# A change to a kernel

A Trainium2 kernel in raw Bass. Each change is traced through the code before it is run; then its result is given, and at the end why.

## The inputs

From the reference program:

~~~python
kernel_name = 'mk_xattn_ffn_d1_seqx_r8_0e5efb'
~~~

The reference program's inputs, by name, type and shape:

~~~text
x: float32 [16, 128, 256]
ctx_2048: float32 [16, 128, 256]
mask_Bx1x2048_fk1: float32 [16, 1, 256]
L0_xattn_Wq: float32 [128, 128]
L0_xattn_bq: float32 [128]
L0_xattn_Wk: float32 [128, 128]
L0_xattn_bk: float32 [128]
L0_xattn_Wv: float32 [128, 128]
L0_xattn_bv: float32 [128]
L0_ffn_w_norm: float32 [256]
L0_ffn_w_gv: float32 [2048, 256]
L0_ffn_w_out: float32 [256, 1024]
~~~

## The kernel

This version passes the check below. Parts that the changes do not touch are left out, as marked.

~~~python
from contextlib import ExitStack
import concourse.bass as bass
from concourse import mybir
F32 = mybir.dt.float32
BF16 = mybir.dt.bfloat16
ALU = mybir.AluOpType
ACT = mybir.ActivationFunctionType
AX = mybir.AxisListType
P = 128
HEADS = 16
HD = 8
STRIPS = 4
SLOTS = HEADS // STRIPS
NEG = 1000000.0
EPS = 1e-5
QB = 127.0
ROUND = 12582912.0
DEPTH = 4
PRODUCT_ROWS = 6 * HD
MASK_ROWS = 6
MAX_ROW = 96
# ... lines 22 to 27 left out
GATE_BANK, VALUE_BANK, UT_BANK, HT_BANK, OUT_BANK = 0, 2, 4, 5, 6
def build(nc, x, ctx_in, mask, wq, bq, wk, bk, wv, bv, w_norm, w_gv, w_out, out):
    B, C, T = x.shape
    D = T
    HID = w_out.shape[1]
    TB = T // P
    GCH = w_gv.shape[0] // P
    OCH = w_out.shape[0] // P
# ... lines 36 to 41 stand in the diff
    scratch_parts = nc.dram_tensor("scratch_parts", [DEPTH, 6, P, T], BF16, kind="Internal").ap()
    scratch_mask = nc.dram_tensor("scratch_mask", [B, 2 * MASK_ROWS, T], BF16, kind="Internal").ap()
    with ExitStack() as ctx:
        def sb(name, shape, dt=F32, stack=ctx):
            return stack.enter_context(nc.sbuf_tensor(name, shape, dt))
        def sem(name):
            return ctx.enter_context(nc.semaphore(name))
        X = sb("X", [P, B, T])
        maskB = sb("maskB", [P, B, T])
        wnB = sb("wnB", [P, D])
        ident = sb("ident", [P, P])
        identb = sb("identb", [P, P], BF16)
        ones = sb("ones", [P, P])
        roundb = sb("roundb", [P, 1])
        slot_rows = sb("slot_rows", [P, 2])
        stats = sb("stats", [P, B, 6])
        mean = sb("mean", [P, B])
        var = sb("var", [P, B])
        var_eps = sb("var_eps", [P, B])
        inv_var = sb("inv_var", [P, B])
        root = sb("root", [P, B])
        newton = sb("newton", [P, B])
        rstd = sb("rstd", [P, B])
        rms = sb("rms", [P, B])
# ... lines 66 to 71 stand in the diff
        wmean = sb("wmean", [P, 2])
        winv = sb("winv", [P, 2])
        half_swg = sb("half_swg", [P, 1])
        swo_q = sb("swo_q", [P, 1])
        attn = ExitStack()
        with attn:
            def sba(name, shape, dt=F32):
                return sb(name, shape, dt, attn)
            qstk = sba("qstk", [P, DEPTH, HEADS, T], BF16)
            kstk = sba("kstk", [P, DEPTH, HEADS, T], BF16)
            vpad = sba("vpad", [P, DEPTH, TB, PAD_V])
            ctxr = sba("ctxr", [P, DEPTH, T])
            parts = sba("parts", [P, 2, 6, T], BF16)
# ... lines 85 to 99 left out
            mask16 = sba("mask16", [B, T])
            mrest = sba("mrest", [B, 3, T])
            mrows = sba("mrows", [B, 2 * MASK_ROWS, T], BF16)
            smT = sba("smT", [P, B, TB])
            with ExitStack() as setup:
                wraw = sb("wraw", [P, GCH * D], F32, setup)
                qraw = sb("qraw", [P, GCH * D], BF16, setup)
            probs = sba("probs", [P, 2 * STRIPS, TB * T])
            xl = sba("xl", [P, 2, T])
            qkf = sba("qkf", [P, 2, 2, T])
            rest_tile = sba("rest", [P, 2, T])
        ffn = ExitStack()
# ... lines 112 to 132 stand in the diff
        ld_m = [sem(f"ld_m{c}") for c in range(XC)]
        ld_c = [sem(f"ld_c{c}") for c in range(DEPTH)]
        ld_gv = sem("ld_gv")
        ld_wo = sem("ld_wo")
        ld_wn = sem("ld_wn")
# ... lines 138 to 142 left out
        act_root = sem("act_root")
        root_in = sem("root_in")
# ... lines 145 to 171 left out
        s_ST = sem("scoresT_ready")
        s_exp = sem("probs_ready")
        s_PV = sem("pv_done")
        s_Oe = sem("o_evacuated")
        s_shuf = sem("den_spread")
        s_mer = sem("slots_merged")
# ... lines 178 to 201 stand in the diff
        def bank(k, n=512, lo=0):
            return ps[:, k, lo:lo + n]
        block = ctx.enter_context(nc.Block())
        def batch(rnd, r):
# ... lines 206 to 211 stand in the diff
            for n, w in enumerate((wq, wk, wv)):
                sp.dma_start(wqkv[:, n, :], w).then_inc(ld_w, 16)
            for n, b_ in enumerate((bq, bk)):
                sp.dma_start(brow[0:1, n, :], b_.rearrange("(o c) -> o c", o=1)).then_inc(ld_w, 16)
            sp.dma_start(bvB[:], bv.rearrange("(o c) -> o c", o=1).to_broadcast([P, P])).then_inc(ld_w, 16)
            for c in range(XC):
                sp.dma_start(X[:, c * BC:(c + 1) * BC, :],
                             x[c * BC:(c + 1) * BC].rearrange("b c t -> c b t")).then_inc(ld_x[c], 16)
# ... lines 220 to 222 left out
            for c in range(XC):
                sp.dma_start(maskB[:, c * BC:(c + 1) * BC, :],
                             mask[c * BC:(c + 1) * BC].rearrange("b o t -> o b t").to_broadcast([P, BC, T])
                             ).then_inc(ld_m[c], 16)
            sp.dma_start(wnB[:], w_norm.rearrange("(o c) -> o c", o=1).to_broadcast([P, D])).then_inc(ld_wn, 16)
            sp.wait_ge(wq_set, 1)
            sp.dma_start(wraw[:, 0:OCH * HID], w_out.rearrange("(g p) d -> p g d", p=P)).then_inc(ld_wo, 16)
# ... lines 230 to 240 left out
            def load_masks_and_keys(rnd, r):
                buf = r % DEPTH
                b = batch(rnd, r)
                if not (isinstance(rnd, int) and b < DEPTH):
                    sp.wait_ge(s_ST, HEADS * (b - 3) + 1)
                for n, stk in enumerate((qstk, kstk)):
                    rows = scratch_mask[b, n * MASK_ROWS:(n + 1) * MASK_ROWS, :]
                    sp.dma_start(stk[PRODUCT_ROWS:PRODUCT_ROWS + MASK_ROWS, buf],
                                 rows.unsqueeze(1).to_broadcast([MASK_ROWS, HEADS, T])).then_inc(s_stk[buf], 16)
# ... lines 250 to 253 left out
            def load_rows(stk, buf, lo, keep):
                src = scratch_parts[buf].rearrange("a (d g) t -> a d (g t)", d=HD)
                rows = stk[:, buf].rearrange("p g t -> p (g t)")
                at = 0
                for n in (3, 2, 1):
                    first = lo if keep else lo + 3 - n
                    sp.dma_start(rows[at:at + n * HD, :],
                                 src[first:first + n].rearrange("a d x -> (a d) x")).then_inc(s_stk[buf], 16)
                    at += n * HD
            def load_max(rnd, r, h):
                sp.wait_ge(s_mTe, 2 * batch(rnd, r) + h + 1)
                for part in range(2):
                    dst = qstk[MAX_ROW + part:MAX_ROW + part + 1, r % DEPTH, 8 * h:8 * h + 8, :]
                    sp.dma_start(dst.rearrange("p g (k t) -> p (g k) t", k=TB),
                                 mTs[HEADS * part:HEADS * (part + 1), h, :]).then_inc(s_mrow[r % DEPTH][h], 16)
# ... lines 269 to 302 left out
            def store(b, par):
                sp.wait_ge(f_o, b + 1)
                sp.dma_start(out[b], fin[:, par, :]).then_inc(f_st[par], 16)
# ... lines 306 to 310 left out
            for c in range(2):
                sp.wait_ge(f_st[c], 16 * (B // 2))
        @block.gpsimd
        def _(pool):
# ... lines 315 to 319 left out
            nc.gpsimd.memset(att[:], 0.0).then_inc(s_x1, 1)
            pool.wait_ge(s_x1, 1)
            nc.gpsimd.memset(roundb[:], ROUND).then_inc(pool_set, 1)
# ... lines 323 to 341 left out
            def rest(rnd, r):
# ... lines 343 to 345 left out
                nc.gpsimd.tensor_tensor(rest_tile[:], qkf[:, r % 2], parts[:, r % 2, 0::5, :],
                                        ALU.subtract).then_inc(s_r1, 1)
            def low(rnd, r):
                pool.wait_ge(s_mid, batch(rnd, r) + 1)
                nc.gpsimd.tensor_tensor(parts[:, r % 2, 2:4, :], rest_tile[:], parts[:, r % 2, 1::3, :],
                                        ALU.subtract).then_inc(s_lo, 1)
            def pad_v(rnd, r):
# ... lines 353 to 356 left out
                for k in range(TB):
                    diag = vpad[:, r % DEPTH, k].rearrange("p (q c) -> p q c", c=SLOT_STEP)[:, :, 0:P] \
                        .rearrange("p q (j e) -> p q j e", e=32)[:, :, :, 0:HD]
                    nc.gpsimd.tensor_tensor(
                        diag, vtmp[:, k].rearrange("p (j q d) -> p q j d", j=STRIPS, q=SLOTS),
                        smT[:, b, k:k + 1].unsqueeze(2).unsqueeze(3).to_broadcast([P, SLOTS, STRIPS, HD]),
                        ALU.mult).then_inc(s_va, 1)
            def merge_slots(rnd, r):
                b = batch(rnd, r)
                pool.wait_ge(s_Oe, b + 1)
                nc.gpsimd.tensor_tensor(num[:, 0, :], num[:, 0, :], num[:, 1, :], ALU.add).then_inc(s_mer, 1)
                pool.wait_ge(s_shuf, 2 * (b + 1))
                nc.gpsimd.tensor_tensor(den[:, 0, :], den[:, 0, :], den[:, 1, :], ALU.add).then_inc(s_mer, 1)
            def add_attention(rnd, r):
                b = batch(rnd, r)
                pool.wait_ge(s_rec, b + 1)
                nc.gpsimd.tensor_tensor(att[:], num[:, 0, :], rden[:], ALU.mult).then_inc(s_at, 1)
                pool.wait_ge(s_at, 2 * b + 1)
                nc.gpsimd.tensor_tensor(att[:], att[:], maskB[:, b, :], ALU.mult).then_inc(s_at, 1)
                pool.wait_ge(s_at, 2 * b + 2)
                nc.gpsimd.tensor_tensor(X[:, b, :], X[:, b, :], att[:], ALU.add).then_inc(s_x1, 1)
            def iteration(rnd, r, first=False, ahead=True):
                if not first:
                    merge_slots(rnd, r - 1)
                if ahead:
                    rest(rnd, r + 3)
# ... lines 383 to 390 stand in the diff
                low(0, b)
            iteration(0, 0, first=True)
            with pool.Fori(0, 3) as rnd:
                for r in range(DEPTH):
                    iteration(rnd, r + 1)
            for r in range(1, DEPTH):
# ... lines 397 to 413 stand in the diff
            nc.scalar.activation(root[:], inv_var[:], ACT.Sqrt).then_inc(act_root, 1)
            def exponential(rnd, r, g):
                b = batch(rnd, r)
                act.wait_ge(s_ST, HEADS * b + g + 1)
                q, j = divmod(g, STRIPS)
                if j == 0 and not (isinstance(rnd, int) and b == 0 and q < 2):
                    act.wait_ge(s_PV, SLOTS * b + q - 1)
                nc.scalar.activation(probs[:, (q % 2) * STRIPS + j, :], bank(ST_BANK + g % 2),
                                     ACT.Exp).then_inc(s_exp, 1)
            def evacuate_o(rnd, r):
                b = batch(rnd, r)
                act.wait_ge(s_PV, SLOTS * (b + 1))
                act.wait_ge(s_x1, b + 1)
                nc.scalar.activation(oraw[:], bank(O_BANK).rearrange("p (a t) -> p a t", a=2), ACT.Copy)
                for region in range(2):
                    last = nc.scalar.activation(num[:, region, :], bank(O_BANK, T, region * T), ACT.Copy,
                                                scale=slot_rows[:, region:region + 1])
                last.then_inc(s_Oe, 1)
            def high(rnd, r):
# ... lines 433 to 436 left out
                nc.scalar.activation(parts[:, r % 2, 0::5, :], qkf[:, r % 2], ACT.Copy).then_inc(s_hi, 1)
            def middle(rnd, r):
                act.wait_ge(s_r1, batch(rnd, r) + 1)
                nc.scalar.activation(parts[:, r % 2, 1::3, :], rest_tile[:], ACT.Copy).then_inc(s_mid, 1)
            def iteration(rnd, r, first=False, ahead=True):
                for n in range(HEADS // 2):
# ... lines 443 to 446 left out
                    if ahead and n == 4:
                        high(rnd, r + 3)
                    if ahead and n == 6:
# ... lines 450 to 454 left out
            iteration(0, 0, first=True)
            with act.Fori(0, 3) as rnd:
                for r in range(DEPTH):
                    iteration(rnd, r + 1)
# ... lines 459 to 481 stand in the diff
                nc.scalar.activation(res[:, par, :], X[:, b, :], ACT.Identity, scale=resid_scale[:, bass.ds(b, 1)],
# ... lines 483 to 509 stand in the diff
            def link(ins):
# ... lines 511 to 540 stand in the diff
                    wT[:, n].rearrange("p (d q j) -> p d q j", d=HD, q=SLOTS),
                    bank(0, P, n * P).rearrange("p (j q d) -> p d q j", j=STRIPS, q=SLOTS),
                    HD ** -0.5 if n == 0 else 1.0, None, ALU.mult)
                nc.vector.tensor_scalar(
                    bperm[0:1, n].rearrange("p (d q j) -> p d q j", d=HD, q=SLOTS),
                    brow[0:1, n].rearrange("p (j q d) -> p d q j", j=STRIPS, q=SLOTS),
                    HD ** -0.5 if n == 0 else 1.0, None, ALU.mult).then_inc(bias_set, 1)
            link(nc.vector.tensor_copy(wT[:, 2], bank(0, P, 2 * P)))
            dve.wait_ge(pe_set, 2)
            for k in range(TB):
                link(nc.vector.tensor_copy(smT[:, :, k], bank(1, B, k * B)))
            nc.vector.tensor_copy(mrest[:, 0], mask16[:])
            link(nc.vector.tensor_scalar(mrest[:, 1], mask16[:], NEG, -NEG, ALU.mult, ALU.add))
            for n in range(2):
                row = n * MASK_ROWS
                first, second, third = ((0, 1, 2), (3, 4), (5,)) if n == 0 else ((0, 3, 5), (1, 4), (2,))
# ... lines 557 to 566 left out
            for n, (loaded, cols) in enumerate(((ld_gv, GCH * D), (ld_wo, OCH * HID))):
# ... lines 568 to 570 left out
                nc.vector.tensor_reduce(wsum[:, n:n + 1], wraw[:, 0:cols], AX.X, ALU.add,
                                        apply_absolute_value=True).then_inc(wsum_set, 1)
# ... lines 573 to 582 left out
                for g in range(4 if n == 0 else 2):
                    dve.wait_ge(wt_set, 4 * n + g + 1)
                    dst = wgvT[:, g // 2, (g % 2) * 1024:(g % 2 + 1) * 1024] if n == 0 else \
                        woT[:, 4 * g:4 * g + 4, :].rearrange("p k d -> p (k d)")
                    nc.vector.tensor_copy(dst, bank(4 + g % 2).bitcast(BF16)).then_inc(wt_out, 1)
            nc.vector.tensor_scalar(half_swg[:], wmean[:, 0:1], 0.5, None, ALU.mult)
            link(nc.vector.tensor_scalar(swo_q[:], wmean[:, 1:2], 1.0 / QB, None, ALU.mult))
            def normalise(rnd, r):
# ... lines 591 to 593 left out
                nc.vector.tensor_scalar(xl[:, r % 2, :], X[:, b, :], mean[:, bass.ds(b, 1)], rstd[:, bass.ds(b, 1)],
                                        ALU.subtract, ALU.mult).then_inc(s_xl, 1)
            def evacuate_qk(rnd, r):
# ... lines 597 to 600 left out
                for n in range(2):
                    nc.vector.scalar_tensor_tensor(out=qkf[:, r % 2, n, :], in0=bank(MISC, T, n * T),
                                                   scalar=bcol[:, n:n + 1], in1=maskB[:, b, :],
                                                   op0=ALU.add, op1=ALU.mult).then_inc(s_qkf, 1)
            def evacuate_v(rnd, r):
# ... lines 606 to 609 left out
                nc.vector.tensor_tensor(vtmp[:], bank(MISC, TB * P).rearrange("p (k c) -> p k c", k=TB),
                                        bvB[:].unsqueeze(1).to_broadcast([P, TB, P]), ALU.add).then_inc(s_vt, 1)
            def maxima(rnd, r, u):
                dve.wait_ge(s_S, 8 * batch(rnd, r) + u + 1)
                src = ps[:, S_BANK + 2 * (u % 2):S_BANK + 2 * (u % 2) + 2, :]
                nc.vector.tensor_reduce(mneg[:, r % 2, 4 * u:4 * u + 4], src.rearrange("p h (k s) -> p (h k) s", k=TB),
                                        AX.X, ALU.max, negate=True).then_inc(s_max, 1)
            def split_maxima(rnd, r, h):
# ... lines 618 to 622 left out
                nc.vector.tensor_tensor(m2[:, r % 2, h, 1, :], half, m2[:, r % 2, h, 0, :],
                                        ALU.subtract).then_inc(s_m2, 1)
            def evacuate_mT(rnd, r, h):
                b = batch(rnd, r)
                dve.wait_ge(s_mT, 2 * b + h + 1)
                if not (isinstance(rnd, int) and b == 0):
                    dve.wait_ge(s_mrow[(r - 1) % DEPTH][h], 32 * (uses(rnd, r - 1) + 1))
                nc.vector.tensor_copy(mTs[:, h, :], bank(MISC, P // 2)[0:2 * HEADS].bitcast(BF16)).then_inc(s_mTe, 1)
# ... lines 631 to 633 left out
            def invert_denominators(rnd, r):
                b = batch(rnd, r)
                dve.wait_ge(s_mer, 2 * (b + 1))
                dve.wait_ge(s_x1, b + 1)
                nc.vector.reciprocal(rden[:], den[:, 0, :]).then_inc(s_rec, 1)
            def iteration(rnd, r, first=False, ahead=True, last=False):
                if ahead:
                    normalise(rnd, r + 3)
                if not last:
                    maxima(rnd, r + 1, 0)
                    maxima(rnd, r + 1, 1)
                evacuate_mT(rnd, r, 1)
                if not first:
                    dve.wait_ge(s_Oe, batch(rnd, r - 1) + 1)
                if not last:
                    maxima(rnd, r + 1, 2)
                if not first:
                    spread_denominators(rnd, r - 1)
                if not last:
                    maxima(rnd, r + 1, 3)
                    split_maxima(rnd, r + 1, 0)
                if ahead:
# ... lines 656 to 666 stand in the diff
                if not last:
                    maxima(rnd, r + 1, 7)
                    split_maxima(rnd, r + 1, 1)
            for c in range(XC):
# ... lines 671 to 675 left out
            for u in range(8):
                maxima(0, 0, u)
                if u == 3:
                    split_maxima(0, 0, 0)
            evacuate_mT(0, 0, 0)
            split_maxima(0, 0, 1)
            iteration(0, 0, first=True)
            with dve.Fori(0, 3) as rnd:
                for r in range(DEPTH):
                    iteration(rnd, r + 1)
# ... lines 686 to 792 stand in the diff
            pe.wait_ge(pool_set, 5)
            for n in range(3):
                last = nc.tensor.transpose(bank(0, P, n * P), wqkv[:, n, :], ident[:])
            last.then_inc(pe_set, 1)
            for k in range(TB):
                last = nc.tensor.transpose(bank(1, B, k * B), mask16[:, k * P:(k + 1) * P], ident[0:B, 0:B])
            last.then_inc(pe_set, 1)
            pe.wait_ge(bias_set, 2)
            for n in range(2):
                last = nc.tensor.matmul(bank(2, 1, n), bperm[0:1, n, :], ones[0:1, 0:1], start=True, stop=True)
            last.then_inc(pe_set, 1)
            for n in range(2):
                pe.wait_ge(wsum_set, n + 1)
                nc.tensor.matmul(bank(3, 1, n), ones[:], wsum[:, n:n + 1], start=True, stop=True).then_inc(pe_set, 1)
                pe.wait_ge(wq_set, n + 1)
                for g in range(4 if n == 0 else 2):
                    if n or g >= 2:
                        pe.wait_ge(wt_out, 4 * n + g - 1)
                    dst = bank(4 + g % 2).bitcast(BF16).rearrange("p (c t) -> p c t", t=P)
                    for c in range(8):
                        at = ((8 * (g % 2) + c) * KCH + g // 2) * P if n == 0 else ((c % 2) * HCH + 4 * g + c // 2) * P
# ... lines 814 to 848 left out
            def scores_transposed(rnd, r, g):
# ... lines 850 to 852 left out
                if not (isinstance(rnd, int) and b == 0 and g < 2):
                    pe.wait_ge(s_exp, HEADS * b + g - 1)
# ... lines 855 to 858 left out
                last.then_inc(s_ST, 1)
            def values(rnd, r, q):
                b = batch(rnd, r)
                pe.wait_ge(s_exp, HEADS * b + STRIPS * (q + 1))
# ... lines 863 to 901 left out
            for g in range(HEADS):
                scores(0, 0, g)
            transpose_maxima(0, 0, 0, s_vt, 3)
            iteration(0, 0, first=True)
            with pe.Fori(0, 3) as rnd:
                for r in range(DEPTH):
                    iteration(rnd, r + 1)
            iteration(3, 1, ahead=False)
            iteration(3, 2, ahead=False)
            iteration(3, 3, ahead=False, last=True)
# ... lines 912 to 935 stand in the diff
                    last = nc.tensor.transpose(dst[:, k, :], uq[:, par, k * P:(k + 1) * P], identb[:])
# ... lines 937 to 965 stand in the diff
    import numpy as _np
    import concourse.bacc as _bacc
    from concourse import mybir as _mybir
    from concourse.bass_utils import run_bass_kernel_spmd as _run
# ... lines 970 to 980 left out
~~~

## The check

Each version is built for the chip and then run in the instruction-level simulator with its race detector on. The run must end, and the outputs must be finite and agree with the reference within bounds. A version can fail by a data race, a semaphore race, a deadlock, NaN or inf, wrong values, a read of memory that it has not written, or a refusal by the build. The simulator fills memory that was never written with NaN and refuses most reads of bytes that still belong to an earlier tile.

## Change 1, to the kernel above

~~~diff
--- before.py
+++ after.py
@@ -36,6 +36,7 @@
     HCH = HID // P
     KCH = D // P
     HALF = HID // 2
+    EARLY = B - 2
     XC = 4
     BC = B // XC
     assert C == P and T == 2 * P and B == 16 and HALF == 512
@@ -66,6 +67,12 @@
         scale1 = sb("scale1", [P, B])
         resid_scale = sb("resid_scale", [P, B])
         resid_bias = sb("resid_bias", [P, B])
+        hmax = sb("hmax", [P, B])
+        hstep = sb("hstep", [P, B])
+        hinv = sb("hinv", [P, B])
+        gate_scale = sb("gate_scale", [P, B])
+        u_scale = sb("u_scale", [P, B])
+        u_scale_q = sb("u_scale_q", [P, B])
         wgvT = sb("wgvT", [P, KCH, 2 * HID], BF16)
         woT = sb("woT", [P, HCH, D], BF16)
         wsum = sb("wsum", [P, 2])
@@ -112,21 +119,22 @@
         with ffn:
             def sbf(name, shape, dt=F32):
                 return sb(name, shape, dt, ffn)
-            hu = sbf("hu", [P, D])
-            hn = sbf("hn", [P, 2, D])
+            hn = sbf("hn", [P, B, D])
             hr = sbf("hr", [P, D])
             hq = sbf("hq", [P, 2, D], BF16)
             hT = sbf("hT", [P, 2, KCH, P], BF16)
-            th = sbf("th", [P, 2, HALF])
+            th = sbf("th", [P, 2, 2, HALF])
             w1 = sbf("w1", [P, 2, HALF])
+            value1 = sbf("value1", [P, HALF])
             wu = sbf("wu", [P, 2, HID])
             ur = sbf("ur", [P, 2, HID])
             uq = sbf("uq", [P, 2, HID], BF16)
             uT = sbf("uT", [P, 2, HCH, P], BF16)
             res = sbf("res", [P, 2, D])
+            oscaled = sbf("oscaled", [P, 2, D])
             fin = sbf("fin", [P, 2, D])
-            sc = sbf("sc", [P, 2, 10])
-        AM, A3, QS, CH, FF, WM, AU, RA, QSU, CO = range(10)
+            sc = sbf("sc", [P, 2, 6])
+        WM, AU, RA, QSU, CO, GS = range(6)
         ps = ctx.enter_context(nc.psum_tensor("ps", [P, 8, 512], F32))
         ld_w = sem("ld_w")
         ld_x = [sem(f"ld_x{c}") for c in range(XC)]
@@ -178,24 +186,26 @@
         s_rec = sem("rden_ready")
         s_at = sem("att_scaled")
         s_x1 = sem("x1_ready")
-        f_stat = sem("ffn_scales_ready")
-        f_u = sem("ffn_centred")
-        f_hn = sem("ffn_normed")
         f_hr = sem("ffn_hrounding")
         f_hq = sem("ffn_hq_ready")
         f_hT = sem("ffn_hT_ready")
         f_hTe = sem("ffn_hT_evacuated")
-        f_gv = sem("ffn_gv_ready")
+        f_g = sem("ffn_gate_ready")
+        f_v = sem("ffn_value_ready")
         f_th = sem("ffn_tanh_ready")
         f_w1 = sem("ffn_gated")
-        f_w = sem("ffn_u_ready")
+        f_vc = sem("ffn_value1_copied")
+        f_w0 = sem("ffn_u_first_half")
+        f_wv = sem("ffn_u_second_half")
         f_chain = sem("ffn_scalar_steps")
         f_sc = sem("ffn_uscale_ready")
+        f_co = sem("ffn_outscale_ready")
         f_t = sem("ffn_u_rounding")
         f_qu = sem("ffn_uq_ready")
         f_uT = sem("ffn_uT_ready")
         f_uTe = sem("ffn_uT_evacuated")
         f_out = sem("ffn_out_ready")
+        f_os = sem("ffn_out_scaled")
         f_res = sem("ffn_residual_ready")
         f_o = sem("ffn_fin_ready")
         f_st = [sem(f"ffn_stored{c}") for c in range(2)]
@@ -206,6 +216,18 @@
             return rnd * DEPTH + r
         def uses(rnd, r):
             return rnd + r // DEPTH
+        def from_batch(n, b):
+            return not (isinstance(b, int) and b < n)
+        def ffn_steps(engine, step):
+            for b in range(3):
+                step(b, b % 2)
+            with engine.Fori(1, B // 2 - 2) as pair:
+                step(pair * 2 + 1, 1)
+                step(pair * 2 + 2, 0)
+            for b in range(B - 3, B):
+                step(b, b % 2)
+        def upto(n, b):
+            return not (isinstance(b, int) and b > n)
         @block.sync
         def _(sp):
             sp.dma_start(mask16[:], mask.rearrange("b o t -> b (o t)")).then_inc(ld_w, 16)
@@ -383,8 +405,8 @@
                 if not first:
                     add_attention(rnd, r - 1)
                 if ahead:
+                    low(rnd, r + 3)
                     pad_v(rnd, r + 3)
-                    low(rnd, r + 3)
             for b in range(3):
                 rest(0, b)
                 pad_v(0, b)
@@ -397,17 +419,22 @@
                 iteration(3, r, ahead=False)
             merge_slots(3, 3)
             add_attention(3, 3)
-            def norm_weight(b, par):
-                pool.wait_ge(f_u, b + 1)
-                if not (isinstance(b, int) and b < 2):
-                    pool.wait_ge(f_hq, b - 1)
-                nc.gpsimd.tensor_tensor(hn[:, par, :], hu[:], wnB[:], ALU.mult).then_inc(f_hn, 1)
-            pool.wait_ge(ld_wn, 16)
-            norm_weight(0, 0)
-            norm_weight(1, 1)
-            with pool.Fori(1, 8) as pair:
-                norm_weight(pair * 2, 0)
-                norm_weight(pair * 2 + 1, 1)
+            def second_half(b, par):
+                pool.wait_ge(f_w1, 2 * b + 2)
+                pool.wait_ge(f_vc, b + 1)
+                nc.gpsimd.tensor_tensor(wu[:, par, HALF:HID], w1[:, 1, :], value1[:], ALU.mult).then_inc(f_wv, 1)
+            def finish(b, par):
+                pool.wait_ge(f_res, b + 1)
+                pool.wait_ge(f_os, b + 1)
+                if from_batch(2, b):
+                    pool.wait_ge(f_st[par], 8 * (b - par))
+                nc.gpsimd.tensor_tensor(fin[:, par, :], oscaled[:, par, :], res[:, par, :], ALU.add).then_inc(f_o, 1)
+            def step(b, par):
+                second_half(b, par)
+                if from_batch(1, b):
+                    finish(b - 1, 1 - par)
+            ffn_steps(pool, step)
+            finish(B - 1, 1)
         @block.scalar
         def _(act):
             act.wait_ge(root_in, 1)
@@ -459,23 +486,32 @@
             for r in range(1, DEPTH):
                 iteration(3, r, ahead=False)
             evacuate_o(3, 3)
-            act.wait_ge(root_in, 2)
-            nc.scalar.activation(root[:], inv_var[:], ACT.Sqrt).then_inc(act_root, 1)
-            act.wait_ge(root_in, 3)
-            nc.scalar.activation(root[:], inv_var[:], ACT.Sqrt).then_inc(act_root, 1)
-            def tanh_gate(b, par, hf):
-                act.wait_ge(f_gv, 2 * b + hf + 1)
-                act.wait_ge(f_hq, b + 1)
-                if not (isinstance(b, int) and b == 0):
-                    act.wait_ge(f_w1, 2 * (b - 1) + hf + 1)
-                nc.scalar.activation(th[:, hf, :], bank(GATE_BANK + hf), ACT.Tanh,
-                                     scale=sc[:, par, CH:CH + 1]).then_inc(f_th, 1)
+            def square_roots(n):
+                for m in (n, n + 1):
+                    act.wait_ge(root_in, m)
+                    nc.scalar.activation(root[:], inv_var[:], ACT.Sqrt).then_inc(act_root, 1)
+            def tanh_gate(b, par):
+                for hf in range(2):
+                    act.wait_ge(f_g, 2 * b + hf + 1)
+                    if from_batch(2, b):
+                        act.wait_ge(f_w1, 2 * (b - 2) + hf + 1)
+                    nc.scalar.activation(th[:, par, hf, :], bank(GATE_BANK + hf), ACT.Tanh,
+                                         scale=sc[:, par, GS:GS + 1]).then_inc(f_th, 1)
+            def copy_value1(b):
+                act.wait_ge(f_v, 2 * b + 1)
+                if from_batch(1, b):
+                    act.wait_ge(f_wv, b)
+                nc.scalar.activation(value1[:], bank(VALUE_BANK + 1), ACT.Copy).then_inc(f_vc, 1)
             def evacuate_hT(b, par):
                 act.wait_ge(f_hT, b + 1)
+                if from_batch(2, b):
+                    act.wait_ge(f_v, 2 * (b - 1))
                 nc.scalar.activation(hT[:, par], bank(HT_BANK, KCH * P // 2).bitcast(BF16)
                                      .rearrange("p (k t) -> p k t", k=KCH), ACT.Copy).then_inc(f_hTe, 1)
             def evacuate_uT(b, par):
                 act.wait_ge(f_uT, b + 1)
+                if from_batch(2, b):
+                    act.wait_ge(f_out, b - 1)
                 nc.scalar.activation(uT[:, par], bank(UT_BANK).bitcast(BF16)
                                      .rearrange("p (k t) -> p k t", k=HCH), ACT.Copy).then_inc(f_uTe, 1)
             def residual(b, par):
@@ -483,27 +519,39 @@
                                      bias=resid_bias[:, bass.ds(b, 1)]).then_inc(f_res, 1)
             def round_u(b, par):
                 act.wait_ge(f_sc, b + 1)
+                if from_batch(2, b):
+                    act.wait_ge(f_qu, b - 1)
                 nc.scalar.activation(ur[:, par, :], wu[:, par, :], ACT.Identity, scale=sc[:, par, QSU:QSU + 1],
                                      bias=roundb[:, 0:1]).then_inc(f_t, 1)
-            def ffn_iteration(b, par, first=False, last=False):
-                tanh_gate(b, par, 0)
-                tanh_gate(b, par, 1)
-                if not last:
-                    evacuate_hT(b + 1, 1 - par)
-                if not first:
+            def scale_output(b, par):
+                act.wait_ge(f_out, b + 1)
+                act.wait_ge(f_co, b + 1)
+                if from_batch(2, b):
+                    act.wait_ge(f_o, b - 1)
+                nc.scalar.activation(oscaled[:, par, :], bank(OUT_BANK, D), ACT.Copy,
+                                     scale=sc[:, par, CO:CO + 1]).then_inc(f_os, 1)
+            def step(b, par):
+                copy_value1(b)
+                if from_batch(1, b):
                     evacuate_uT(b - 1, 1 - par)
+                if upto(B - 2, b):
+                    tanh_gate(b + 1, 1 - par)
                 round_u(b, par)
+                if from_batch(2, b):
+                    act.wait_ge(f_o, b - 1)
+                if upto(B - 3, b):
+                    evacuate_hT(b + 2, par)
                 residual(b, par)
-            act.wait_ge(f_stat, 1)
+                if from_batch(1, b):
+                    scale_output(b - 1, 1 - par)
+            square_roots(2)
             evacuate_hT(0, 0)
-            ffn_iteration(0, 0, first=True)
-            ffn_iteration(1, 1)
-            ffn_iteration(2, 0)
-            with act.Fori(1, 7) as pair:
-                ffn_iteration(pair * 2 + 1, 1)
-                ffn_iteration(pair * 2 + 2, 0)
-            ffn_iteration(15, 1, last=True)
-            evacuate_uT(15, 1)
+            square_roots(4)
+            evacuate_hT(1, 1)
+            tanh_gate(0, 0)
+            ffn_steps(act, step)
+            evacuate_uT(B - 1, 1)
+            scale_output(B - 1, 1)
         @block.vector
         def _(dve):
             steps = [0]
@@ -511,30 +559,31 @@
                 steps[0] += 1
                 ins.then_inc(dve_step, 1)
                 dve.wait_ge(dve_step, steps[0])
-            def moments():
-                link(nc.vector.tensor_tensor(mean[:], stats[:, :, 1], stats[:, :, 4], ALU.add))
-                link(nc.vector.tensor_scalar(mean[:], mean[:], 0.5, None, ALU.mult))
-                link(nc.vector.tensor_tensor(newton[:], stats[:, :, 1], stats[:, :, 4], ALU.subtract))
-                link(nc.vector.tensor_tensor(newton[:], newton[:], newton[:], ALU.mult))
-                link(nc.vector.tensor_tensor(var[:], stats[:, :, 2], stats[:, :, 5], ALU.add))
-                link(nc.vector.tensor_scalar(newton[:], newton[:], 0.25, None, ALU.mult))
-                link(nc.vector.scalar_tensor_tensor(out=var[:], in0=var[:], scalar=1.0 / T, in1=newton[:],
-                                                    op0=ALU.mult, op1=ALU.add))
-            def rsqrt(dst, n):
-                nc.vector.reciprocal(inv_var[:], var_eps[:]).then_inc(root_in, 1)
+            def moments(lo, hi):
+                for b in range(lo, hi):
+                    last = nc.vector.bn_stats(stats[:, b, :], X[:, b, :])
+                link(last)
+                m, n, v = mean[:, lo:hi], newton[:, lo:hi], var[:, lo:hi]
+                link(nc.vector.tensor_tensor(m, stats[:, lo:hi, 1], stats[:, lo:hi, 4], ALU.add))
+                nc.vector.tensor_scalar(m, m, 0.5, None, ALU.mult)
+                link(nc.vector.tensor_tensor(n, stats[:, lo:hi, 1], stats[:, lo:hi, 4], ALU.subtract))
+                link(nc.vector.tensor_tensor(n, n, n, ALU.mult))
+                nc.vector.tensor_tensor(v, stats[:, lo:hi, 2], stats[:, lo:hi, 5], ALU.add)
+                link(nc.vector.tensor_scalar(n, n, 0.25, None, ALU.mult))
+                link(nc.vector.scalar_tensor_tensor(out=v, in0=v, scalar=1.0 / T, in1=n, op0=ALU.mult, op1=ALU.add))
+            def rsqrt(dst, lo, hi, n):
+                nc.vector.reciprocal(inv_var[:, lo:hi], var_eps[:, lo:hi]).then_inc(root_in, 1)
                 dve.wait_ge(act_root, n)
-                link(nc.vector.tensor_tensor(newton[:], var_eps[:], root[:], ALU.mult))
-                link(nc.vector.tensor_tensor(newton[:], newton[:], root[:], ALU.mult))
-                link(nc.vector.tensor_scalar(newton[:], newton[:], -0.5, 1.5, ALU.mult, ALU.add))
-                link(nc.vector.tensor_tensor(dst[:], newton[:], root[:], ALU.mult))
+                v, y, w = var_eps[:, lo:hi], root[:, lo:hi], newton[:, lo:hi]
+                link(nc.vector.tensor_tensor(w, v, y, ALU.mult))
+                link(nc.vector.tensor_tensor(w, w, y, ALU.mult))
+                link(nc.vector.tensor_scalar(w, w, -0.5, 1.5, ALU.mult, ALU.add))
+                link(nc.vector.tensor_tensor(dst[:, lo:hi], w, y, ALU.mult))
             for c in range(XC):
                 dve.wait_ge(ld_x[c], 16)
-                for b in range(c * BC, (c + 1) * BC):
-                    last = nc.vector.bn_stats(stats[:, b, :], X[:, b, :])
-            link(last)
-            moments()
+            moments(0, B)
             link(nc.vector.tensor_scalar(var_eps[:], var[:], EPS, None, ALU.add))
-            rsqrt(rstd, 1)
+            rsqrt(rstd, 0, B, 1)
             dve.wait_ge(pe_set, 1)
             for n in range(2):
                 nc.vector.tensor_scalar(
@@ -656,11 +705,11 @@
                     evacuate_qk(rnd, r + 3)
                 if not last:
                     maxima(rnd, r + 1, 4)
+                    maxima(rnd, r + 1, 5)
+                    evacuate_mT(rnd, r + 1, 0)
                 if not first:
                     invert_denominators(rnd, r - 1)
                 if not last:
-                    maxima(rnd, r + 1, 5)
-                    evacuate_mT(rnd, r + 1, 0)
                     maxima(rnd, r + 1, 6)
                 if ahead:
                     evacuate_v(rnd, r + 3)
@@ -686,107 +735,111 @@
             iteration(3, 1, ahead=False)
             iteration(3, 2, ahead=False)
             iteration(3, 3, ahead=False, last=True)
+            def centre_and_weigh(lo, hi):
+                for b in range(lo, hi):
+                    last = nc.vector.scalar_tensor_tensor(out=hn[:, b, :], in0=X[:, b, :], scalar=mean[:, b:b + 1],
+                                                          in1=wnB[:], op0=ALU.subtract, op1=ALU.mult)
+                link(last)
+            def magnitudes(lo, hi):
+                for b in range(lo, hi):
+                    last = nc.vector.tensor_reduce(hmax[:, b:b + 1], hn[:, b, :], AX.X, ALU.max,
+                                                   apply_absolute_value=True)
+                link(last)
+            def scales(lo, hi, n):
+                c = slice(lo, hi)
+                link(nc.vector.tensor_scalar(var_eps[:, c], var[:, c], EPS, None, ALU.add))
+                rsqrt(rstd, lo, hi, n)
+                link(nc.vector.tensor_tensor(var_eps[:, c], var[:, c], rstd[:, c], ALU.mult))
+                link(nc.vector.tensor_tensor(var_eps[:, c], var_eps[:, c], rstd[:, c], ALU.mult))
+                link(nc.vector.tensor_scalar(var_eps[:, c], var_eps[:, c], EPS, None, ALU.add))
+                rsqrt(rms, lo, hi, n + 1)
+                link(nc.vector.tensor_tensor(scale1[:, c], rstd[:, c], rms[:, c], ALU.mult))
+                link(nc.vector.tensor_tensor(hmax[:, c], hmax[:, c], scale1[:, c], ALU.mult))
+                link(nc.vector.tensor_scalar(hstep[:, c], hmax[:, c], EPS, 1.0 / QB, ALU.max, ALU.mult))
+                link(nc.vector.reciprocal(hinv[:, c], hstep[:, c]))
+                nc.vector.tensor_tensor(hinv[:, c], hinv[:, c], scale1[:, c], ALU.mult)
+                link(nc.vector.tensor_scalar(gate_scale[:, c], hstep[:, c], half_swg[:, 0:1], None, ALU.mult))
+                link(nc.vector.tensor_tensor(u_scale[:, c], gate_scale[:, c], gate_scale[:, c], ALU.mult))
+                link(nc.vector.tensor_scalar(u_scale[:, c], u_scale[:, c], 2.0, None, ALU.mult))
+                nc.vector.tensor_scalar(u_scale_q[:, c], u_scale[:, c], QB, None, ALU.mult)
+                nc.vector.tensor_scalar(resid_scale[:, c], rstd[:, c], 1.0, None, ALU.add)
+                link(nc.vector.tensor_tensor(resid_bias[:, c], mean[:, c], rstd[:, c], ALU.mult))
+                link(nc.vector.tensor_scalar(resid_bias[:, c], resid_bias[:, c], -1.0, None, ALU.mult))
+            def give_gate_scale(b, par):
+                nc.vector.tensor_copy(sc[:, par, GS:GS + 1], gate_scale[:, bass.ds(b, 1)])
+            def quantise_h(b, par):
+                if from_batch(1, b):
+                    dve.wait_ge(f_hq, b)
+                nc.vector.tensor_scalar(hr[:], hn[:, b, :], hinv[:, bass.ds(b, 1)], ROUND,
+                                        ALU.mult, ALU.add).then_inc(f_hr, 1)
+                dve.wait_ge(f_hr, b + 1)
+                if from_batch(2, b):
+                    dve.wait_ge(f_hT, b - 1)
+                nc.vector.tensor_scalar(hq[:, par, :], hr[:], ROUND, QB, ALU.subtract, ALU.min).then_inc(f_hq, 1)
+            def gate(b, par, hf):
+                dve.wait_ge(f_th, 2 * b + hf + 1)
+                if hf and from_batch(1, b):
+                    dve.wait_ge(f_wv, b)
+                nc.vector.scalar_tensor_tensor(out=w1[:, hf, :], in0=th[:, par, hf, :], scalar=1.0,
+                                               in1=bank(GATE_BANK + hf), op0=ALU.add, op1=ALU.mult).then_inc(f_w1, 1)
+            def first_half(b, par):
+                dve.wait_ge(f_w1, 2 * b + 1)
+                dve.wait_ge(f_v, 2 * b + 2)
+                nc.vector.tensor_tensor(wu[:, par, 0:HALF], w1[:, 0, :], bank(VALUE_BANK), ALU.mult).then_inc(f_w0, 1)
+            def scale_u(b, par):
+                dve.wait_ge(f_w0, b + 1)
+                dve.wait_ge(f_wv, b + 1)
+                nc.vector.tensor_reduce(sc[:, par, WM:WM + 1], wu[:, par, :], AX.X, ALU.max,
+                                        apply_absolute_value=True).then_inc(f_chain, 1)
+                dve.wait_ge(f_chain, 3 * b + 1)
+                nc.vector.tensor_scalar(sc[:, par, AU:AU + 1], sc[:, par, WM:WM + 1], u_scale[:, bass.ds(b, 1)], EPS,
+                                        ALU.mult, ALU.max).then_inc(f_chain, 1)
+                dve.wait_ge(f_chain, 3 * b + 2)
+                nc.vector.reciprocal(sc[:, par, RA:RA + 1], sc[:, par, AU:AU + 1]).then_inc(f_chain, 1)
+                dve.wait_ge(f_chain, 3 * b + 3)
+                nc.vector.tensor_scalar(sc[:, par, QSU:QSU + 1], sc[:, par, RA:RA + 1], u_scale_q[:, bass.ds(b, 1)],
+                                        None, ALU.mult).then_inc(f_sc, 1)
+                if from_batch(2, b):
+                    dve.wait_ge(f_os, b - 1)
+                nc.vector.tensor_scalar(sc[:, par, CO:CO + 1], sc[:, par, AU:AU + 1], swo_q[:, 0:1], None,
+                                        ALU.mult).then_inc(f_co, 1)
+            def quantise_u(b, par):
+                dve.wait_ge(f_t, b + 1)
+                if from_batch(2, b):
+                    dve.wait_ge(f_uT, b - 1)
+                nc.vector.tensor_scalar(uq[:, par, :], ur[:, par, :], ROUND, QB, ALU.subtract, ALU.min).then_inc(f_qu, 1)
+            def step(b, par):
+                gate(b, par, 0)
+                gate(b, par, 1)
+                if upto(B - 3, b):
+                    give_gate_scale(b + 2, par)
+                if from_batch(1, b):
+                    quantise_u(b - 1, 1 - par)
+                first_half(b, par)
+                scale_u(b, par)
+                if upto(B - 4, b):
+                    quantise_h(b + 3, 1 - par)
+            dve.wait_ge(s_x1, EARLY + 1)
+            moments(0, EARLY)
+            dve.wait_ge(ld_wn, 16)
+            dve.wait_ge(s_ST, HEADS * (EARLY + 1))
+            centre_and_weigh(0, EARLY)
             dve.wait_ge(s_Oe, B)
             spread_denominators(3, 3)
+            magnitudes(0, EARLY)
             invert_denominators(3, 3)
+            scales(0, EARLY, 2)
+            for b in range(2):
+                give_gate_scale(b, b)
+            for b in range(3):
+                quantise_h(b, b % 2)
             dve.wait_ge(s_x1, B + 1)
-            for b in range(B):
-                last = nc.vector.bn_stats(stats[:, b, :], X[:, b, :])
-            link(last)
-            moments()
-            link(nc.vector.tensor_scalar(var_eps[:], var[:], EPS, None, ALU.add))
-            rsqrt(rstd, 2)
-            link(nc.vector.tensor_tensor(var_eps[:], var[:], rstd[:], ALU.mult))
-            link(nc.vector.tensor_tensor(var_eps[:], var_eps[:], rstd[:], ALU.mult))
-            link(nc.vector.tensor_scalar(var_eps[:], var_eps[:], EPS, None, ALU.add))
-            rsqrt(rms, 3)
-            link(nc.vector.tensor_tensor(scale1[:], rstd[:], rms[:], ALU.mult))
-            link(nc.vector.tensor_scalar(resid_scale[:], rstd[:], 1.0, None, ALU.add))
-            link(nc.vector.tensor_tensor(resid_bias[:], mean[:], rstd[:], ALU.mult))
-            nc.vector.tensor_scalar(resid_bias[:], resid_bias[:], -1.0, None, ALU.mult).then_inc(f_stat, 1)
-            def centre(b):
-                if not (isinstance(b, int) and b == 0):
-                    dve.wait_ge(f_hn, b)
-                nc.vector.tensor_scalar(hu[:], X[:, b, :], mean[:, bass.ds(b, 1)], scale1[:, bass.ds(b, 1)],
-                                        ALU.subtract, ALU.mult).then_inc(f_u, 1)
-            CHAIN = 8
-            def quantise_h(b, par, base):
-                dve.wait_ge(f_hn, b + 1)
-                nc.vector.tensor_reduce(sc[:, par, AM:AM + 1], hn[:, par, :], AX.X, ALU.max,
-                                        apply_absolute_value=True).then_inc(f_chain, 1)
-                dve.wait_ge(f_chain, base + 1)
-                nc.vector.tensor_scalar(sc[:, par, A3:A3 + 1], sc[:, par, AM:AM + 1], EPS, 1.0 / QB,
-                                        ALU.max, ALU.mult).then_inc(f_chain, 1)
-                dve.wait_ge(f_chain, base + 2)
-                nc.vector.reciprocal(sc[:, par, QS:QS + 1], sc[:, par, A3:A3 + 1]).then_inc(f_chain, 1)
-                nc.vector.tensor_scalar(sc[:, par, CH:CH + 1], sc[:, par, A3:A3 + 1], half_swg[:, 0:1], None,
-                                        ALU.mult)
-                dve.wait_ge(f_chain, base + 3)
-                nc.vector.tensor_scalar(hr[:], hn[:, par, :], sc[:, par, QS:QS + 1], ROUND,
-                                        ALU.mult, ALU.add).then_inc(f_hr, 1)
-                dve.wait_ge(f_hr, b + 1)
-                if not (isinstance(b, int) and b < 2):
-                    dve.wait_ge(f_hT, b - 1)
-                nc.vector.tensor_scalar(hq[:, par, :], hr[:], ROUND, QB, ALU.subtract, ALU.min).then_inc(f_hq, 1)
-            def gate_and_value(b, par, hf):
-                dve.wait_ge(f_th, 2 * b + hf + 1)
-                nc.vector.scalar_tensor_tensor(out=w1[:, hf, :], in0=th[:, hf, :], scalar=1.0,
-                                               in1=bank(GATE_BANK + hf), op0=ALU.add, op1=ALU.mult).then_inc(f_w1, 1)
-                dve.wait_ge(f_w1, 2 * b + hf + 1)
-                nc.vector.tensor_tensor(wu[:, par, hf * HALF:(hf + 1) * HALF], w1[:, hf, :],
-                                        bank(VALUE_BANK + hf), ALU.mult).then_inc(f_w, 1)
-            def scale_u(b, par, base):
-                dve.wait_ge(f_w, 2 * b + 2)
-                nc.vector.tensor_scalar(sc[:, par, FF:FF + 1], sc[:, par, CH:CH + 1], sc[:, par, CH:CH + 1], 2.0,
-                                        ALU.mult, ALU.mult).then_inc(f_chain, 1)
-                nc.vector.tensor_reduce(sc[:, par, WM:WM + 1], wu[:, par, :], AX.X, ALU.max,
-                                        apply_absolute_value=True).then_inc(f_chain, 1)
-                dve.wait_ge(f_chain, base + 2)
-                nc.vector.tensor_scalar(sc[:, par, AU:AU + 1], sc[:, par, WM:WM + 1], sc[:, par, FF:FF + 1], EPS,
-                                        ALU.mult, ALU.max).then_inc(f_chain, 1)
-                dve.wait_ge(f_chain, base + 3)
-                nc.vector.reciprocal(sc[:, par, RA:RA + 1], sc[:, par, AU:AU + 1]).then_inc(f_chain, 1)
-                nc.vector.tensor_scalar(sc[:, par, CO:CO + 1], sc[:, par, AU:AU + 1], swo_q[:, 0:1], None,
-                                        ALU.mult).then_inc(f_chain, 1)
-                dve.wait_ge(f_chain, base + 5)
-                nc.vector.tensor_scalar(sc[:, par, QSU:QSU + 1], sc[:, par, RA:RA + 1], sc[:, par, FF:FF + 1], QB,
-                                        ALU.mult, ALU.mult).then_inc(f_sc, 1)
-            def quantise_u(b, par):
-                dve.wait_ge(f_t, b + 1)
-                nc.vector.tensor_scalar(uq[:, par, :], ur[:, par, :], ROUND, QB, ALU.subtract, ALU.min).then_inc(f_qu, 1)
-            def finish(b, par, stored):
-                dve.wait_ge(f_out, b + 1)
-                dve.wait_ge(f_res, b + 1)
-                if stored is not None:
-                    dve.wait_ge(f_st[par], stored)
-                nc.vector.scalar_tensor_tensor(out=fin[:, par, :], in0=bank(OUT_BANK, D), scalar=sc[:, par, CO:CO + 1],
-                                               in1=res[:, par, :], op0=ALU.mult, op1=ALU.add).then_inc(f_o, 1)
-            def ffn_iteration(b, par, stored, first=False, ahead=True):
-                base = 6 + CHAIN * b if ahead else 6 + CHAIN * 14 + 5 * (b - 14)
-                if ahead:
-                    centre(b + 2)
-                gate_and_value(b, par, 0)
-                gate_and_value(b, par, 1)
-                scale_u(b, par, base)
-                if ahead:
-                    quantise_h(b + 2, par, base + 5)
-                quantise_u(b, par)
-                if not first:
-                    finish(b - 1, 1 - par, stored)
-            centre(0)
-            quantise_h(0, 0, 0)
-            centre(1)
-            quantise_h(1, 1, 3)
-            ffn_iteration(0, 0, None, first=True)
-            ffn_iteration(1, 1, None)
-            ffn_iteration(2, 0, None)
-            with dve.Fori(1, 6) as pair:
-                ffn_iteration(pair * 2 + 1, 1, 16 * pair)
-                ffn_iteration(pair * 2 + 2, 0, 16 * pair)
-            ffn_iteration(13, 1, 16 * 6)
-            ffn_iteration(14, 0, 16 * 6, ahead=False)
-            ffn_iteration(15, 1, 16 * 7, ahead=False)
-            finish(15, 1, 16 * 7)
+            moments(EARLY, B)
+            centre_and_weigh(EARLY, B)
+            magnitudes(EARLY, B)
+            scales(EARLY, B, 4)
+            ffn_steps(dve, step)
+            quantise_u(B - 1, 1)
         @block.tensor
         def _(pe):
             pe.wait_ge(ld_w, 16 * 7)
@@ -912,24 +965,31 @@
             values(3, 3, SLOTS - 1)
             def transpose_h(b, par):
                 pe.wait_ge(f_hq, b + 1)
+                if from_batch(1, b):
+                    pe.wait_ge(f_hTe, b)
                 dst = bank(HT_BANK, KCH * P // 2).bitcast(BF16).rearrange("p (k t) -> p k t", k=KCH)
                 for k in range(KCH):
                     last = nc.tensor.transpose(dst[:, k, :], hq[:, par, k * P:(k + 1) * P], identb[:])
                 last.then_inc(f_hT, 1)
-            def gate_value(b, par):
+            def project(b, par, which, hf):
+                at = (HID if which == 0 else 0) + hf * HALF
+                for k in range(KCH):
+                    last = nc.tensor.matmul(bank((GATE_BANK, VALUE_BANK)[which] + hf), hT[:, par, k, :],
+                                            wgvT[:, k, at:at + HALF], start=(k == 0), stop=(k == KCH - 1))
+                last.then_inc((f_g, f_v)[which], 1)
+            def project_gate(b, par):
                 pe.wait_ge(f_hTe, b + 1)
                 for hf in range(2):
-                    for which in range(2):
-                        if not (isinstance(b, int) and b == 0):
-                            pe.wait_ge((f_w1, f_w)[which], 2 * (b - 1) + hf + 1)
-                        at = (HID if which == 0 else 0) + hf * HALF
-                        for k in range(KCH):
-                            last = nc.tensor.matmul(bank((GATE_BANK, VALUE_BANK)[which] + hf), hT[:, par, k, :],
-                                                    wgvT[:, k, at:at + HALF], start=(k == 0), stop=(k == KCH - 1))
-                    last.then_inc(f_gv, 1)
+                    if from_batch(1, b):
+                        pe.wait_ge(f_w1, 2 * (b - 1) + hf + 1)
+                    project(b, par, 0, hf)
+            def project_value(b, par, hf):
+                if from_batch(1, b):
+                    pe.wait_ge((f_w0, f_vc)[hf], b)
+                project(b, par, 1, hf)
             def transpose_u(b, par):
                 pe.wait_ge(f_qu, b + 1)
-                if not (isinstance(b, int) and b == 0):
+                if from_batch(1, b):
                     pe.wait_ge(f_uTe, b)
                 dst = bank(UT_BANK).bitcast(BF16).rearrange("p (k t) -> p k t", k=HCH)
                 for k in range(HCH):
@@ -937,29 +997,32 @@
                 last.then_inc(f_uT, 1)
             def down(b, par):
                 pe.wait_ge(f_uTe, b + 1)
-                if not (isinstance(b, int) and b == 0):
-                    pe.wait_ge(f_o, b)
+                if from_batch(1, b):
+                    pe.wait_ge(f_os, b)
                 for k in range(HCH):
                     last = nc.tensor.matmul(bank(OUT_BANK, D), uT[:, par, k, :], woT[:, k, :],
                                             start=(k == 0), stop=(k == HCH - 1))
                 last.then_inc(f_out, 1)
-            def ffn_iteration(b, par, first=False, last=False):
-                gate_value(b, par)
-                if not last:
-                    transpose_h(b + 1, 1 - par)
-                if not first:
+            def step(b, par):
+                if upto(B - 2, b):
+                    project_gate(b + 1, 1 - par)
+                    project_value(b + 1, 1 - par, 1)
+                if from_batch(1, b):
                     transpose_u(b - 1, 1 - par)
+                if upto(B - 2, b):
+                    project_value(b + 1, 1 - par, 0)
+                if upto(B - 3, b):
+                    transpose_h(b + 2, par)
+                if from_batch(1, b):
                     down(b - 1, 1 - par)
             transpose_h(0, 0)
-            ffn_iteration(0, 0, first=True)
-            ffn_iteration(1, 1)
-            ffn_iteration(2, 0)
-            with pe.Fori(1, 7) as pair:
-                ffn_iteration(pair * 2 + 1, 1)
-                ffn_iteration(pair * 2 + 2, 0)
-            ffn_iteration(15, 1, last=True)
-            transpose_u(15, 1)
-            down(15, 1)
+            transpose_h(1, 1)
+            project_gate(0, 0)
+            project_value(0, 0, 1)
+            project_value(0, 0, 0)
+            ffn_steps(pe, step)
+            transpose_u(B - 1, 1)
+            down(B - 1, 1)
 _INS = ['x', 'ctx_2048', 'mask_Bx1x2048_fk1', 'L0_xattn_Wq', 'L0_xattn_bq', 'L0_xattn_Wk', 'L0_xattn_bk',
         'L0_xattn_Wv', 'L0_xattn_bv', 'L0_ffn_w_norm', 'L0_ffn_w_gv', 'L0_ffn_w_out']
 def kernel(**inputs):
~~~

### Trace

1. The hunks in order.
- `EARLY = B - 2` = 14.
- Six [P, B] fp32 tiles are added (`hmax` to `u_scale_q`).
- FFN tiles: `hu` goes, `hn` becomes [P, 16, 256], `th` gains a parity, `value1` and `oscaled` are new, `sc` has 6 columns.
- Semaphores: `f_stat, f_u, f_hn, f_gv, f_w` go; `f_g, f_v, f_vc, f_w0, f_wv, f_co, f_os` come.
- `from_batch`, `upto` and `ffn_steps` are added.
- Pool: `low` precedes `pad_v`; the FFN part becomes `second_half` and `finish`.
- ACT: square roots in two pairs, a copy of value half 1, a scaled output, new order.
- DVE: `moments` and `rsqrt` take column ranges, `invert_denominators` moves later, statistics split 14 + 2, FFN rewritten.
- PE: gate and value projections separate (banks 0-1, 2-3), transposes in banks 4, 5, output in 6.

2. Space and aliasing. `attn` closes before `ffn` opens, so both begin at one offset. `qstk` takes 4*16*256*2 = 32 KiB, `kstk` the next 32. In KiB the FFN tiles are hn 16, hr 1, hq 1, hT 1, th 8, w1 4, value1 2, wu 8, ur 8, uq 4, uT 4, res 2, oscaled 2, fin 2 = 63, plus 48 bytes of `sc`. Everything lies under `qstk` and `kstk`; `num`, `den`, `rden`, `att`, wherever declared in the left-out lines, follow them. Permanent growth is 384 bytes, too small to sum.

3. Does the early `hn` write hit live `qstk`? `centre_and_weigh(0, 14)` writes bytes 0 to 14335. One `qstk` buffer is 8192 bytes, so these are buffers 0 and 1, last used by batches 12 and 13. The guard is `dve.wait_ge(s_ST, HEADS * (EARLY + 1))` = 240, the last transposed score of batch 14. The Trainium skill states that MATMULs start and complete in program order, so the readers of 12 and 13 are finished, and the DMAs that filled those rows were waited for by these readers. Batches 14 and 15 are in buffers 2 and 3. `hr`, `hq`, `hT` and part of `th` lie in buffer 2, but their first write follows `dve.wait_ge(s_Oe, B)`, after all PE attention. Closed.

4. Is X ready early? `s_x1` is 1 from the memset plus one per batch; batches 0 to 13 give 15 = EARLY + 1. Pool then writes only X[14] and X[15]. The second part waits for 17. `wnB` is covered by `dve.wait_ge(ld_wn, 16)`, which replaces Pool's wait. `mean` is overwritten only after every `normalise`.

5. Statistics chain. In `moments`, `m * 0.5` is unlinked, but its input was linked and a link follows before any reader; `v` is the same. In `scales`, `hinv * scale1`, `u_scale_q` and `resid_scale` each have a later link before use. Formula: `hn` lacks `scale1`, `hmax` is multiplied by it, and `hinv` = scale1/hstep, so the quantised value matches the old one up to rounding. `u_scale` = 2*gate_scale^2 is the old FF.

6. Roots. ACT reads all of `inv_var`; columns 14 and 15 hold values from `rsqrt(rstd, 0, B, 1)`, so nothing is unwritten. `root_in` reaches 2, 3 for the first pair and 4, 5 for the second; `act_root` is waited at 2, 3, 4, 5. Each `rsqrt` ends linked before the next reciprocal, so `root` is not overwritten under a reader.

7. Start-up deadlock? ACT runs roots 2-3, `evacuate_hT(0)`, roots 4-5, `evacuate_hT(1)`. DVE must pass `quantise_h(2)`, which needs f_hT >= 1: PE `transpose_h(0)` needs only f_hq 1. Then DVE waits s_x1 17, supplied by Pool after `invert_denominators(3, 3)`, already issued. PE `transpose_h(1)` needs f_hTe 1, which ACT gives before the second roots. No cycle.

8. Moved attention work. DVE `invert(r-1)` now follows maxima 5 and `evacuate_mT(r+1, 0)`. The latter waits for the max-row load of r, one iteration older. Pool's `rest(r+3)` still precedes `add_attention(r-1)`, so ACT's `middle` can run, then `low`, then `pad_v`. `evacuate_o(r-1)` needs s_x1 from r-2 only. Parts of the PE and SP orders are left out; no printed wait closes a cycle.

9. Loop coverage. `ffn_steps` does 0, 1, 2; pair 1..5 gives 3..12; then 13, 14, 15. The loop's greatest b is 12: `quantise_h(15)` is allowed by `upto(B - 4, b)`, so index 15 is the last. `evacuate_hT` and `transpose_h` end at b = 13 with 15. Parity of b+3 is 1-par, of b+2 par.

10. PSUM reuse, middle b = 7. `project_gate(8)` needs f_w1 15, 16: both gate reads of 7 are done, and each came after its tanh. `project_value(8, ., 1)` needs f_vc 8, the copy of batch 7; half 0 needs f_w0 8. As half 1 is projected first, f_v is 2b+1 for half 1 and 2b+2 for half 0, exactly what `copy_value1` and `first_half` wait for. Bank 4 is guarded by f_uTe, 5 by f_hTe, 6 by f_os. Pool touches only SBUF copies, and each DVE operation has one PSUM input.

11. SBUF reuse. `hT(b)` waits f_v 2(b-1), both values of b-2. `th` waits f_w1 of b-2. `w1[1]` waits f_wv b; `value1` also. `wu` first half: `quantise_u(b-1)` waited f_t b, so `round_u(b-2)` has read it. `wu` second half on Pool has no direct f_t wait: is the ACT read of b-2 ordered? `pool.wait_ge(f_vc, b + 1)` is met by `copy_value1(b)`, later on ACT's strict FIFO, with the same f_t chain through DVE's f_w1 2b+2: `gate(b)` follows `quantise_u(b-2)`, which waited f_t b-1. Closed. `ur`, `uq`, `uT`, `res`, `oscaled` wait on f_qu, f_uT, f_out, f_o, f_o at b-1.

12. `GS` is written without an increment. `give_gate_scale(b+2)` is in DVE step b; `tanh_gate(b+2)` waits f_g, whose `project_gate(b+2)` waits f_w1 from `gate(b+1)`, a later DVE instruction. The overwrite follows f_th 2b+2, so the old read is over. `QSU` is protected by f_t, `CO` by f_os b-1. `f_chain` gains three per batch: 3b+1, +2, +3 match.

13. `finish`: `8 * (b - par)` is 16 at b = 2 and 3, 32 at 4 and 5, the stores of that parity so far. Correct.

14. Steady deadlock, step b. DVE gate(b) uses tanh from ACT step b-1; PE gate(b+1) follows; ACT `copy_value1(b)` frees value 1; DVE `quantise_u(b-1)` lets PE transpose, then ACT evacuates; Pool `second_half(b)` lets `scale_u(b)`, then `round_u(b)`. Pool's `finish(b-2)` before it needs f_os b-1 from ACT step b-1, backed by PE `down(b-2)`. `scale_output(b-1)` needs PE `down(b-1)`, whose f_os b-1 is older. The tail drains batch 15 on every engine.

15. Nothing is left open among the printed lines. The riskiest new access is the early `hn` write over `qstk`, closed by the `s_ST` wait of 240; next is `GS`, closed by f_w1 through `project_gate`. The remaining doubt is the unprinted attention order around the moved `invert_denominators`. The forecast is a pass.

Verdict before the run: it passes the check (chance of passing: 85 in 100).

### Result

The version passed the check.

## Why change 1 passed

A near version failed with a data race:

~~~text
RaceCondition: Single-core race (core 0)
WRITE(hr) without proper synchronization with prior op READ(hr) which is DVE instruction #487, but this WRITE is only synchronized with DVE instructions through #486.
Prior Instruction I-2447 : DVE TensorScalarPtr wait:S[ffn_hrounding]>=1 out=[dt.bfloat16@hq_set:[[512, 128], [1, 256]]] in=[dt.float32@hr_set:[[256, 128], [1, 256]], 12582912, 127] op0=AluOpType.subtract reverse0=False op1=AluOpType.min reverse1=False apply_transpose=False is_tensor_scalar_addr=False is_scalar_tensor_tensor=False is_tensor_tensor_scan=False negate_second_output=False  update:S[ffn_hq_ready]++1
[cut]
~~~

From that version to this one (the hunks that bear on the fault; 6 others are left out):

~~~diff
--- before.py
+++ after.py
@@ -766,5 +766,9 @@
                 link(nc.vector.tensor_tensor(resid_bias[:, c], mean[:, c], rstd[:, c], ALU.mult))
                 link(nc.vector.tensor_scalar(resid_bias[:, c], resid_bias[:, c], -1.0, None, ALU.mult))
+            def give_gate_scale(b, par):
+                nc.vector.tensor_copy(sc[:, par, GS:GS + 1], gate_scale[:, bass.ds(b, 1)])
             def quantise_h(b, par):
+                if from_batch(1, b):
+                    dve.wait_ge(f_hq, b)
                 nc.vector.tensor_scalar(hr[:], hn[:, b, :], hinv[:, bass.ds(b, 1)], ROUND,
                                         ALU.mult, ALU.add).then_inc(f_hr, 1)
~~~

The easiest place to break is `hr`, a single fp32 tile without parity that `quantise_h` rewrites for each batch. The last DVE operation of one call reads `hr` into `hq`, and the first of the next call overwrites it. `dve.wait_ge(f_hr, b + 1)` covers only the write before the read. At start-up the calls for batches 0, 1 and 2 follow each other directly.

The line that keeps it right is `dve.wait_ge(f_hq, b)`. The `hq` operation increments `f_hq` when it completes, so for batch 1 the wait for 1 proves that batch 0's read of `hr` is over; the same holds at every later b.

The near version lacked that wait. Its message names a `WRITE(hr)` against a `READ(hr)` by DVE instruction #487, synchronised only through #486. The prior instruction waits `S[ffn_hrounding]>=1` and updates `ffn_hq_ready`, so it is batch 0's rounding step. The later write is likely batch 1's; the message does not print it.

The deciding rule comes from the message: between two VectorE compute instructions, a write must be ordered after an earlier read even on one engine. The Trainium skill measures same-engine stale reads after writes on VectorE, not this write after a read, so harm on a chip is unclear and not run.

The trace in hindsight. The forecast was right. The trace did not reach the deciding risk, though: step 11 goes through SBUF reuse and leaves out `hr` and `hq`, and step 7 reads `quantise_h` only for deadlock. Step 15's "Nothing is left open among the printed lines" therefore claims more than was checked, since the `hr` overwrite was never closed.

The other reasons stand: step 3's `s_ST` count of 240 and step 12's ordering of `GS` recount correctly, as do the 63 KiB of step 2 and the `f_st` values of step 13. Step 8 rested partly on left-out PE and sync lines; the pass settles that doubt for the simulator only.

To carry over. When a chain on VectorE reuses one unparitied scratch tile for successive batches, check that the next write waits on the completion of the last read, not only on the earlier write; this checker demands it on the same engine too.
